# A change to a kernel

A Trainium2 kernel in raw Bass. Each change is traced through the code before it is run; then its result is given, and at the end why.

## The inputs

From the reference program:

~~~python
kernel_name = 'mk_prb_d1_jaxref_r4_c800f6'
_drawn_inputs = setup_inputs
def setup_inputs(seed: int=0):
    np.random.seed(seed)
    _w = jnp.asarray
    def _L0_attn_setup():
        import jax, jax.numpy as jnp
        import numpy as np
        B, S, D = (2, 512, 256)
        N_HEADS, N_KV_HEADS = (16, 4)
        HEAD_DIM = D // N_HEADS
        KV_GROUPS = N_HEADS // N_KV_HEADS
        ROPE_BASE = 10000.0
        def _apply_rope(t, cos, sin):
            t1, t2 = jnp.split(t, 2, axis=-1)
            return jnp.concatenate([t1 * cos - t2 * sin, t1 * sin + t2 * cos], axis=-1)
        key = jax.random.key(seed)
        ks = jax.random.split(key, 5)
        s = 0.02
        return {'x': jax.random.normal(ks[0], (B, S, D), dtype=jnp.float32), 'wq': jax.random.normal(ks[1], (D, D), dtype=jnp.float32) * s, 'wk': jax.random.normal(ks[2], (D, N_KV_HEADS * HEAD_DIM), dtype=jnp.float32) * s, 'wv': jax.random.normal(ks[3], (D, N_KV_HEADS * HEAD_DIM), dtype=jnp.float32) * s, 'wo': jax.random.normal(ks[4], (D, D), dtype=jnp.float32) * s}
    _L0_attn_in = _L0_attn_setup()
    def _L0_ffn_setup():
        import jax, jax.numpy as jnp
        import numpy as np
        B, N, D = (4, 512, 256)
        SPARSITY = 0.01
        key = jax.random.key(seed)
        k1, k2, k3 = jax.random.split(key, 3)
        x = jax.random.normal(k1, (B, N, D), dtype=jnp.float32)
        spatial = jax.random.normal(k2, (D, D), dtype=jnp.float32) * 0.02
        freq = jnp.fft.fft(spatial, axis=-1)
        k = int(D * SPARSITY)
        mag = jnp.abs(freq)
        kth = jax.lax.top_k(mag, k)[0][:, -1:]
        w_sparse = jnp.where(mag >= kth, freq, 0.0 + 0j)
        bias = jax.random.normal(k3, (D,), dtype=jnp.float32) * 0.01
        return {'x': x, 'w_freq_real': jnp.real(w_sparse).astype(jnp.float32), 'w_freq_imag': jnp.imag(w_sparse).astype(jnp.float32), 'bias': bias}
    _L0_ffn_in = _L0_ffn_setup()
    _d = {'L0_attn_x': _L0_attn_in['x'], 'L0_attn_wq': _L0_attn_in['wq'], 'L0_attn_wk': _L0_attn_in['wk'], 'L0_attn_wv': _L0_attn_in['wv'], 'L0_attn_wo': _L0_attn_in['wo'], 'L0_ffn_w_freq_real': _L0_ffn_in['w_freq_real'], 'L0_ffn_w_freq_imag': _L0_ffn_in['w_freq_imag'], 'L0_ffn_bias': _L0_ffn_in['bias']}
    _x0 = _d['L0_attn_x']
    _d['L0_attn_x'] = jax.random.normal(jax.random.fold_in(jax.random.key(seed), 1), (2, 2048, 256), dtype=_x0.dtype)
    del _x0
    return _d
def setup_inputs(seed=0):
    import zlib
    import numpy as np
    out = dict(_drawn_inputs(seed))
    spreads = {}
    factors = {'L0_attn_wq': 8.0,
     'L0_attn_wk': 8.0,
     'L0_attn_wv': 8.0,
     'L0_attn_wo': 8.0,
     'L0_ffn_bias': 27.383}
    for name, (base, spread) in spreads.items():
        noise = np.random.default_rng([zlib.crc32(name.encode()), seed]).standard_normal(out[name].shape)
        drawn = base * np.exp(spread * noise) if base else spread * noise
        out[name] = jnp.asarray(drawn.astype(out[name].dtype))
    for name, factor in factors.items():
        out[name] = (out[name] * factor).astype(out[name].dtype)
    return out
~~~

## The kernel

This version passes the check below. Parts that the changes do not touch are left out, as marked.

~~~python
import concourse.bass as bass
from concourse import mybir
from contextlib import ExitStack
def attention_fourier_block(nc, x, wq, wk, wv, wo, w_re, w_im, bias, dft, rope, out):
    fp32 = mybir.dt.float32
    bf16 = mybir.dt.bfloat16
    f32r = mybir.dt.float32r
    ALU = mybir.AluOpType
    ACT = mybir.ActivationFunctionType
    AX = mybir.AxisListType
    P = 128
    NB, SEQ, D = x.shape
    KV = 4
# ... lines 14 to 19 left out
    CH = 512
    CT = CH // P
    NJ = SEQ // CH
    CHUNKS = NB * NJ
    STEPS = CHUNKS * KV
    BTILES = SEQ // P
    ROWS = 3 * HD
    FULL = ROWS + 2
    HALF = 64
    KS = NJ + 2
    XS = 4
    OS = 6
    TWO = OS * CH // D
# ... lines 33 to 35 left out
    LAG = 2
    DEEP = 3
    VW = HD + 1
# ... lines 39 to 45 stand in the diff
    BY_HALF = (0, 2, 1, 3)
    USES = (4, 4, 2, 2)
    PART_ROWS = (0, 0, 1)
# ... lines 49 to 51 left out
    scratch = nc.dram_tensor("parts_scratch", [CHUNKS, 2, D + KD, CH], fp32, kind="Internal").ap()
# ... lines 53 to 68 left out
    UNITS = [units(n // KV % NJ) for n in range(STEPS)]
# ... lines 70 to 77 left out
        return n, g - BEGIN[n]
    A_USES, LAST_OF = [], []
    for n in range(STEPS):
# ... lines 81 to 88 stand in the diff
        since = at - late
        if since < 4:
            return None
# ... lines 92 to 94 left out
    def schedule():
        pe, act, dve, pool, dma = [], 0.0, 0.0, [], []
        now, mode, half = 0.0, "", [0.0, 0.0]
        ring = [0.0] * len(OPENING)
# ... lines 99 to 113 stand in the diff
                for cc in range(CHUNKS - 1) for h in range(2) for kind, i in (("e", 0), ("e2", 0), ("e3", 0), ("e3", 1))]
        normed = {}
        on_at = {}
# ... lines 117 to 119 left out
        def add_pool(ready, rank, job):
            nonlocal asked
            asked += 1
            pool_jobs.append((ready, rank, asked, job))
        def run_pool(until):
            nonlocal pool_free
            while pool_jobs:
                at = max(pool_free, min(e[0] for e in pool_jobs))
# ... lines 128 to 133 left out
                pool_free = at + took
# ... lines 135 to 161 left out
        def issue_dma(ready, job):
# ... lines 163 to 166 left out
            sp_free = start + count * (0.62 if job[0] in ("shift", "store") else 0.45)
# ... lines 168 to 180 left out
            elif job[0] == "out":
                outs[job[1], job[2]] = landed
                if job[2] == 1 and job[1] + NJ < CHUNKS:
                    waiting_x.append((landed, job[1] + NJ))
# ... lines 185 to 190 left out
        def run_dma():
# ... lines 192 to 201 left out
            for e in list(waiting_x):
                if e[0] <= now:
                    waiting_x.remove(e)
# ... lines 205 to 350 left out
        def do_stage():
            job = stage.pop(0)
            took = {"t": 0.45, "qk": 1.75, "v": 1.0}[job[0]]
            stage.insert(0, job)
            ready = stage_ready()
            stage.pop(0)
            end = full("full", took, ready)
            pe.append(job)
            if job[0] == "t":
                take(job, on_act(end, 0.53))
                if job[2] == 1:
                    xnT_at[job[1]] = act + 0.1
            elif job[0] == "qk":
# ... lines 364 to 370 stand in the diff
                take(job, on_act(end, 0.32))
        def do_back():
            job = back[0]
# ... lines 374 to 385 left out
            else:
                end = full("full", 1.8, ready)
                take(job, on_act(end, 0.32, adds.get((cc, h - 1, job[3]) if h else (cc - 1, 1, job[3]), 0.0)))
                e3_at[cc, h, job[3]] = end
                for k, e in enumerate(pool_jobs):
# ... lines 391 to 397 stand in the diff
            for t in range(2):
                add_pool(0.0, 2.0, ("ones", slot, t))
        while next_v < TOTAL or back or ahead < CT:
            if late is None and next_a == len(A_USES) and not stage and not back:
# ... lines 402 to 430 left out
            else:
                first = min(ready.values())
                assert first < big, (ready, next_b, next_v, next_a, stage[:1], back[:1])
# ... lines 434 to 441 left out
        run_pool(now)
        return pe, pool, dma, bank, seq_a, late
    PE_ORDER, POOL_ORDER, DMA_ORDER, BANK, SEQ_A, LATE = schedule()
# ... lines 445 to 450 stand in the diff
            n, u = where(job[1])
            if u == 0:
# ... lines 453 to 459 left out
        elif job[0] not in ("a", "x3"):
# ... lines 461 to 465 left out
    def back_job(e):
        return SEQ_A.index(("e", e // 2, e % 2))
# ... lines 468 to 474 left out
    with ctx:
# ... lines 476 to 483 left out
        k_st = sb("k_st", [P, KS, KV, CH], f32r)
# ... lines 485 to 501 left out
        sin_sb = sb("sin_sb", [P, SEQ], fp32)
# ... lines 503 to 509 left out
        ident = sb("ident", [P, P], fp32)
# ... lines 511 to 517 left out
        bn = sb("bn", [P, CHUNKS * CT, 6], fp32)
        stat = sb("stat", [P, CHUNKS * CT, 2], fp32)
        var = sb("var", [P, CHUNKS * CT], fp32)
        std = sb("std", [P, CHUNKS * CT], fp32)
        rstd = sb("rstd", [P, CHUNKS * CT], fp32)
        tmp = sb("tmp", [P, CHUNKS * CT], fp32)
        tmp2 = sb("tmp2", [P, CHUNKS * CT], fp32)
        pmax = sb("pmax", [P, R, CT, NJ], fp32)
# ... lines 526 to 528 left out
        rl = sb("rl", [P, 2, NH], fp32)
        psA = pb("psA", [P, 4, 512], fp32)
        psS = pb("psS", [P, RING, 512], fp32)
# ... lines 532 to 538 stand in the diff
            "psO_zeroed",
            "bank_full", "bank_free", "a_full", "a_free", "pv_done", "o_copied", "diag_masked",
            "smax_ready", "spart_ready", "spartT_ready", "shift_in_0", "shift_in_1",
            "rl_ready", "o_normed", "out_ready", "out_stored",
            "end_turned", "end_rl", "end_normed", "end_back", "end_copied", "end_full", "end_added")}
        x_in = [sem(f"x_in{c}") for c in range(NJ)]
        stored = (S["stored_0"], S["stored_1"])
        q_in = [sem(f"q_in{n}") for n in range(2 * KV)]
        k_in = [sem(f"k_in{cc}") for cc in range(CHUNKS)]
# ... lines 548 to 559 left out
        def slot_of(cc):
            return cc % KS
        def q_loads(n):
            return n // (2 * KV) + (0 if n % (2 * KV) in (2, 3) else 1)
        def xt(cc, i):
            return cc % NJ * CT + i
        def key_slot(n, tile):
# ... lines 567 to 573 stand in the diff
            return sum(4 for k in range(m % 2, m, 2))
        def diags_upto(g):
            return sum(1 for k in range(g) if diag_of(k) is not None)
# ... lines 577 to 582 left out
        def _(sp):
            def store(m):
                if m in FIRST:
                    sp.wait_ge(S["first_parts"], 2 * FIRST.index(m) + 2)
                else:
                    sp.wait_ge(S["parts_done"], 2 * turned_by_pool(m) + 2)
                cc = m // 3
                w = KV if m % 3 == 0 else 2 * KV
                at = D if m % 3 == 0 else (m % 3 - 1) * P
                for half in range(2):
                    for part in range(2):
                        rows = scratch[cc, part, at:at + w * HD, :].rearrange("(h m n) s -> m h n s", m=2, n=N8)
# ... lines 595 to 601 stand in the diff
                    for row, part in enumerate(KEY_ROWS):
                        sp.dma_start(k_st[t * HALF + row * HD:t * HALF + (row + 1) * HD, slot_of(cc), :, :].bitcast(fp32),
                                     scratch[cc, part, D:D + KD, :].rearrange("(g d) s -> d g s", g=KV)).then_inc(k_in[cc], 16)
            def load_q(n, t):
                cc, g = n // KV, n % KV
                m = 3 * cc + 1 + t
                sp.wait_ge(stored[m % 2], 16 * (stores_before(m) + 4))
                if n >= 2 * KV:
                    sp.wait_ge(S["pv_done"], BEGIN[n - 2 * KV + 1])
                at = slice(t * P + 2 * g * HD, t * P + 2 * (g + 1) * HD)
                for row, part in enumerate(PART_ROWS):
                    sp.dma_start(q_st[t * HALF + row * HD:t * HALF + (row + 1) * HD, n % (2 * KV), :, :].bitcast(fp32),
                                 scratch[cc, part, at, :].rearrange("(h d) s -> d h s", d=HD)).then_inc(q_in[n % (2 * KV)], 16)
            def load_first_q(t, rest):
                m = 1 + t
                sp.wait_ge(stored[m % 2], 16 * (stores_before(m) + 4))
                steps = slice(1, KV) if rest else slice(0, 1)
                at = slice(t * P + 2 * HD, (t + 1) * P) if rest else slice(t * P, t * P + 2 * HD)
                for row, part in enumerate(PART_ROWS):
                    sp.dma_start(q_st[t * HALF + row * HD:t * HALF + (row + 1) * HD, steps, :, :].rearrange("d g r s -> d (g r) s").bitcast(fp32),
                                 scratch[0, part, at, :].rearrange("(h d) s -> d h s", d=HD)).then_inc(q_in[1 if rest else 0], 16)
            def load_shift(n):
                sp.wait_ge(S["spartT_ready"], n + 1)
                for t in range(2):
                    rows = q_st[t * HALF + ROWS:t * HALF + FULL, n % (2 * KV), :, :].bitcast(fp32)
                    rows = rows.rearrange("o r (i k s) -> o (r i) k s", i=CT, k=CT)
                    for k in range(CT):
                        sp.dma_start(rows[:, :, k, :], spartT[32 * k + 16 * t:32 * k + 16 * (t + 1), n % 2, :]).then_inc(shift_in[n % 2], 16)
            def store_out(cc, h):
                sp.wait_ge(S["out_ready"], CT * cc + 2 * h + 2)
                sp.dma_start(out_v[:, CT * cc + 2 * h:CT * cc + 2 * h + 2, :], x_sb[:, xt(cc, 2 * h):xt(cc, 2 * h) + 2, :]).then_inc(S["out_stored"], 16)
            for m in range(2):
                sp.dma_start(rope_sb[:, m, 0:CT, :], rope[m, 0:CH, :].rearrange("(t p) n -> p t n", p=P)).then_inc(S["rope_in"], 16)
            for i in range(CT):
                sp.dma_start(x_sb[:, i:i + 1, :], x_v[:, i:i + 1, :]).then_inc(x_in[0], 16)
            sp.dma_start(wq_raw, wq.rearrange("(c p) n -> p c n", p=P)).then_inc(S["wqk_in"], 16)
            sp.dma_start(wk_raw, wk.rearrange("(c p) n -> p c n", p=P)).then_inc(S["wqk_in"], 16)
            sp.dma_start(wf[:, 0], w_re.rearrange("(c p) n -> p c n", p=P)).then_inc(S["dft_in"], 16)
            sp.dma_start(wf[:, 1], w_im.rearrange("(c p) n -> p c n", p=P)).then_inc(S["dft_in"], 16)
            sp.dma_start(dft_sb, dft.rearrange("m (c p) n -> p m c n", p=P)).then_inc(S["dft_in"], 16)
            for m in range(2):
                sp.dma_start(rope_sb[:, m, CT:BTILES, :], rope[m, CH:SEQ, :].rearrange("(p t) n -> p t n", p=P)).then_inc(S["rest_in"], 16)
            sp.dma_start(w_sb[:, :, VC0:VC0 + KD], wv.rearrange("(c p) n -> p c n", p=P)).then_inc(S["wv_in"], 16)
            for c in range(1, NJ):
                sp.dma_start(x_sb[:, c * CT:(c + 1) * CT, :], x_v[:, c * CT:(c + 1) * CT, :]).then_inc(x_in[c], 16)
            sp.dma_start(bias_sb[:, :], bias.rearrange("(a n) -> a n", a=1).broadcast_to([P, D])).then_inc(S["bias_in"], 16)
            sp.dma_start(wo_sb[:, :, :], wo.rearrange("(c p) n -> p c n", p=P)).then_inc(S["wo_in"], 16)
            sp.dma_start(x_two, x_v[:, BTILES:BTILES + TWO, :]).then_inc(S["x_two_in"], 16)
            sp.dma_start(x_last, x_v[:, BTILES + TWO:2 * BTILES, :]).then_inc(S["x_two_in"], 16)
            store(0)
# ... lines 652 to 658 stand in the diff
                if job[0] == "shift":
                    load_shift(job[1])
                elif job[0] == "store":
                    store(job[1])
# ... lines 663 to 669 left out
                else:
                    cc = job[1]
                    sp.wait_ge(S["out_stored"], 32 * (cc - NJ + 1))
                    sp.dma_start(x_sb[:, xt(cc, 0):xt(cc, CT), :], x_v[:, CT * cc:CT * (cc + 1), :]).then_inc(x_in[cc % NJ], 16)
            for t in range(CT):
                sp.wait_ge(S["end_added"], t + 1)
                at = CT * (CHUNKS - 1) + t
                sp.dma_start(out_v[:, at:at + 1, :], x_sb[:, xt(CHUNKS - 1, t):xt(CHUNKS - 1, t) + 1, :]).then_inc(S["out_stored"], 16)
            sp.wait_ge(S["out_stored"], 32 * (CHUNKS - 1) + 16 * CT)
        @block.gpsimd
        def _(pool):
            def half(t):
# ... lines 682 to 688 stand in the diff
                                    pattern=[[-1, P]], channel_multiplier=1).then_inc(S["ident_ready"], 1)
            nc.gpsimd.memset(mask_l[:, :, :], 0.0).then_inc(S["const_ready"], 1)
            nc.gpsimd.memset(mask_r[:, :, :], 0.0).then_inc(S["const_ready"], 1)
            nc.gpsimd.memset(v_sb[:, :, :, :], 0.0).then_inc(S["const_ready"], 1)
            pool.wait_ge(S["const_ready"], 3)
            nc.gpsimd.memset(v_sb[:, :, :, HD:HD + 1], 1.0).then_inc(S["const_ready"], 1)
            pool.wait_ge(S["const_ready"], 4)
            for t in range(2):
                made = 4 + 6 * t
                nc.gpsimd.affine_select(out=mask_l[half(t), 0, :], in_=mask_l[half(t), 0, :], compare_op=ALU.not_equal, fill=1.0, base=0,
                                        pattern=[[-1, P]], channel_multiplier=1).then_inc(S["const_ready"], 1)
                nc.gpsimd.affine_select(out=mask_l[half(t), 1, 0:P - 1], in_=mask_l[half(t), 1, 0:P - 1], compare_op=ALU.not_equal, fill=1.0, base=HALF,
                                        pattern=[[-1, P - 1]], channel_multiplier=1).then_inc(S["const_ready"], 1)
                for h in range(2):
                    nc.gpsimd.affine_select(out=mask_r[half(t), h, :], in_=mask_r[half(t), h, :], compare_op=ALU.is_ge, fill=NEG, base=0,
                                            pattern=[[-1, HALF]], channel_multiplier=1).then_inc(S["const_ready"], 1)
                pool.wait_ge(S["const_ready"], made + 4)
                nc.gpsimd.affine_select(out=mask_l[half(t), 1, 0:HALF], in_=mask_l[half(t), 1, 0:HALF], compare_op=ALU.not_equal, fill=1.0, base=-(HALF - 1),
                                        pattern=[[0, HALF]], channel_multiplier=1).then_inc(S["const_ready"], 1)
                nc.gpsimd.affine_select(out=mask_r[half(t), 1, :], in_=mask_r[half(t), 1, :], compare_op=ALU.not_equal, fill=NEG, base=-(HALF - 1),
                                        pattern=[[0, HALF]], channel_multiplier=1).then_inc(S["const_ready"], 1)
                pool.wait_ge(S["const_ready"], made + 6)
            def normalise(cc):
                pool.wait_ge(x_in[cc % NJ], 16 * (cc // NJ + (CT if cc % NJ == 0 else 1)))
# ... lines 713 to 727 left out
            def rotate(m, s):
                span = slice(m // 3 % NJ * CH, (m // 3 % NJ + 1) * CH)
                base, made = 4 * turned_by_pool(m), 2 * turned_by_pool(m)
                other = parts[:, m % 2, 1, :].bitcast(fp32)
                if s == 0:
                    pool.wait_ge(S["bank_free"], BANK["qk", m] + 1)
                    if made > 0:
                        pool.wait_ge(S["parts_done"], made)
                    nc.gpsimd.tensor_tensor(turn[:, :], qc[:, m % 2, :], cos_sb[:, span], ALU.mult).then_inc(S["turn_done"], 1)
                elif s == 1:
                    pool.wait_ge(S["turn_done"], base + 1)
                    pool.wait_ge(stored[m % 2], 16 * stores_before(m))
                    nc.gpsimd.tensor_tensor(other[0:HALF, :], qc[HALF:P, m % 2, :], sin_sb[HALF:P, span], ALU.mult).then_inc(S["turn_done"], 1)
                    pool.wait_ge(S["turn_done"], base + 2)
                elif s == 2:
                    pool.wait_ge(S["turn_done"], base + 2)
                    nc.gpsimd.tensor_tensor(other[HALF:P, :], qc[0:HALF, m % 2, :], sin_sb[0:HALF, span], ALU.mult).then_inc(S["turn_done"], 1)
                    pool.wait_ge(S["turn_done"], base + 3)
                elif s == 3:
                    pool.wait_ge(S["turn_done"], base + 3)
                    nc.gpsimd.tensor_tensor(turn[:, :], turn[:, :], other, ALU.add).then_inc(S["turn_done"], 1)
                elif s == 4:
                    pool.wait_ge(S["turn_done"], base + 4)
                    nc.gpsimd.tensor_copy(parts[:, m % 2, 0, :], turn[:, :]).then_inc(S["parts_done"], 1)
                else:
                    pool.wait_ge(S["parts_done"], made + 1)
                    nc.gpsimd.tensor_tensor(parts[:, m % 2, 1, :], turn[:, :], parts[:, m % 2, 0, :].bitcast(fp32), ALU.subtract).then_inc(S["parts_done"], 1)
# ... lines 755 to 768 left out
            def done_by(job, masks, adds, biases):
                if job[0] == "mask":
                    return S["diag_masked"], masks
                if job[0] == "add":
                    return S["out_ready"], adds
                if job[0] == "bias":
                    return S["bias_added"], biases
# ... lines 776 to 782 stand in the diff
            pool.wait_ge(S["xn_first"], CT)
            repeat = rope_sb[:, :, CT:BTILES, :].rearrange("p m t (o n) -> p m t o n", o=1)
            nc.gpsimd.tensor_copy(rep_cos, repeat[:, 0].broadcast_to([P, BTILES - CT, P // N8, N8])).then_inc(S["rest_ready"], 1)
            for to, span in ((rep_sin, slice(0, 2 * CT)), (rep_sin_rest, slice(2 * CT, 3 * CT))):
                source = repeat[:, 1, span].broadcast_to([P, span.stop - span.start, P // N8 // 2, N8])
# ... lines 788 to 801 stand in the diff
                    masks += 1
                elif job[0] == "add":
                    add_out(job[1], job[2], job[3])
                    adds += 1
                elif job[0] == "bias":
                    add_bias(job[1])
                    biases += 1
                elif job[0] == "n":
                    normalise(job[1])
                elif job[0] == "ones":
                    ones_rows(job[1], job[2])
                else:
                    rotate(job[1], job[2])
                before = job
        @block.scalar
        def _(act):
            def tables(m, k):
                act.wait_ge(S["bank_full"], BANK["rope", m, k] + 1)
                bank = psS[:, BANK["rope", m, k] % RING, :]
                to = (cos_sb, sin_sb)[m]
                if k == 0:
                    nc.scalar.activation(to[:, 0:CH], bank, ACT.Copy).then_inc(S["bank_free"], 1)
                else:
                    rest = to[:, CH:SEQ].rearrange("p (s t) -> p t s", t=BTILES - CT)[:, (k - 1) * CT:k * CT, :]
                    bank = bank.rearrange("p (t s) -> p t s", t=CT)
                    nc.scalar.activation(rest, bank, ACT.Copy).then_inc(S["bank_free"], 1)
            def copy_xnT(cc, c):
                act.wait_ge(S["bank_full"], BANK["t", cc, c] + 1)
                if cc == XS - 1 and c == 0:
                    act.wait_ge(S["bn_ready"], CHUNKS * CT)
                if cc >= XS and c == 0:
                    act.wait_ge(S["bank_full"], BANK["e3", cc - XS, 1, 1] + 1)
                nc.scalar.activation(xnT[:, cc % XS, c, :], psS[:, BANK["t", cc, c] % RING, :], ACT.Copy).then_inc(S["bank_free"], 1)
            def copy_qk(m):
                act.wait_ge(S["bank_full"], BANK["qk", m] + 1)
                if m - 2 in FIRST:
                    act.wait_ge(S["first_turn"], 3 * FIRST.index(m - 2) + 3)
                elif m >= 2:
                    act.wait_ge(S["turn_done"], 4 * turned_by_pool(m - 2) + 3)
                nc.scalar.activation(qc[:, m % 2, :], psS[:, BANK["qk", m] % RING, :], ACT.Copy).then_inc(S["bank_free"], 1)
            def copy_v(cc):
                act.wait_ge(S["bank_full"], BANK["v", cc] + 1)
                if cc < KS:
                    act.wait_ge(S["const_ready"], 4)
                else:
                    act.wait_ge(S["pv_done"], chunk_begin(NJ))
                to = v_sb[:, slot_of(cc) * CT:(slot_of(cc) + 1) * CT, :, 0:HD].rearrange("p t g d -> p (t g) d")
                nc.scalar.activation(to, psS[:, BANK["v", cc] % RING, 0:CT * KD].rearrange("p (t d) -> p t d", d=HD), ACT.Copy).then_inc(S["bank_free"], 1)
            def copy_onT(cc, h):
                act.wait_ge(S["bank_full"], BANK["e2", cc, h] + 1)
                before = ("e3", cc, 0, 1) if h == 1 else ("e3", cc - 1, 1, 1)
                if before in BANK:
                    act.wait_ge(S["bank_full"], BANK[before] + 1)
                nc.scalar.activation(o_nT[:, :, :].rearrange("p i n -> p (i n)"), psS[:, BANK["e2", cc, h] % RING, :], ACT.Copy).then_inc(S["bank_free"], 1)
            def copy_e3(cc, h, i):
# ... lines 857 to 859 left out
                nc.scalar.activation(e3_sb[:, i, :], psS[:, BANK["e3", cc, h, i] % RING, 0:D], ACT.Copy).then_inc(S["bank_free"], 1)
            def roots(lo, hi, k):
                act.wait_ge(S["var_ready"], k + 1)
                nc.scalar.activation(std[:, lo:hi], var[:, lo:hi], ACT.Sqrt).then_inc(S["std_ready"], 1)
            def exps(g, k):
                n, u = where(g)
                _, s0, count, _ = UNITS[n][u]
                hp, w = R // count, CH - s0
# ... lines 868 to 872 left out
                nc.scalar.activation(prob[:, g % DEEP, r0:r0 + hp, s0:CH],
                                     bank_at(bank)[:, 0:hp * w].rearrange("p (h s) -> p h s", h=hp), ACT.Exp).then_inc(S["bank_free"], 1)
            def copy_sums(n):
# ... lines 876 to 878 left out
                if n == 0:
                    act.wait_ge(S["bn_ready"], CHUNKS * CT)
                nc.scalar.activation(oraw[:, n % OS, :], psO[:, :], ACT.Copy).then_inc(S["o_copied"], 1)
            def copy_first(m, c):
# ... lines 883 to 888 stand in the diff
            copy_xnT(0, 0)
            copy_xnT(0, 1)
            roots(CT, 2 * CT, 1)
            copy_qk(0)
# ... lines 893 to 915 stand in the diff
                    copy_sums(job[1])
                elif job[0] == "t":
                    copy_xnT(job[1], job[2])
                elif job[0] == "qk":
                    copy_qk(job[1])
                elif job[0] == "v":
                    copy_v(job[1])
# ... lines 923 to 926 left out
            for t in range(CT):
                act.wait_ge(S["end_back"], t + 1)
                if t >= 2:
                    act.wait_ge(S["end_full"], t - 1)
                else:
                    act.wait_ge(S["bank_full"], BANK["e3", CHUNKS - 2, 1, 1] + 1)
# ... lines 933 to 939 stand in the diff
                            dve.wait_ge(x_in[t // CT], 16 * CT if t == 0 else 16)
                        rows = x_sb[:, t, :]
                    else:
                        if t == BTILES:
# ... lines 944 to 949 stand in the diff
                dve.wait_ge(S["stat_ready"], hi)
                nc.vector.tensor_scalar(var[:, lo:hi], stat[:, lo:hi, 1], EPS, None, ALU.add).then_inc(S["var_ready"], 1)
            def newton(lo, hi, k):
                bt = slice(lo, hi)
# ... lines 954 to 963 left out
            def rotate(m):
                dve.wait_ge(S["bank_free"], BANK["qk", m] + 1)
                span = slice(m // 3 * CH, (m // 3 + 1) * CH)
                k = FIRST.index(m)
                if k > 0:
                    dve.wait_ge(S["first_parts"], 2 * k)
                nc.vector.tensor_tensor(turn_0[0:HALF, 1, :], qc[HALF:P, m % 2, :], sin_sb[HALF:P, span], ALU.mult).then_inc(S["first_turn"], 1)
                nc.vector.tensor_tensor(turn_0[HALF:P, 1, :], qc[0:HALF, m % 2, :], sin_sb[0:HALF, span], ALU.mult).then_inc(S["first_turn"], 1)
                nc.vector.tensor_tensor(turn_0[:, 0, :], qc[:, m % 2, :], cos_sb[:, span], ALU.mult).then_inc(S["first_turn"], 1)
                dve.wait_ge(S["first_turn"], 3 * k + 3)
                nc.vector.tensor_tensor(turn_0[:, 0, :], turn_0[:, 0, :], turn_0[:, 1, :], ALU.add).then_inc(S["first_sum"], 1)
                dve.wait_ge(S["first_sum"], k + 1)
                if m >= 2:
                    dve.wait_ge(stored[m % 2], 16 * stores_before(m))
                nc.vector.tensor_copy(parts[:, m % 2, 0, :], turn_0[:, 0, :]).then_inc(S["first_parts"], 1)
                dve.wait_ge(S["first_parts"], 2 * k + 1)
                nc.vector.tensor_tensor(parts[:, m % 2, 1, :], turn_0[:, 0, :], parts[:, m % 2, 0, :].bitcast(fp32), ALU.subtract).then_inc(S["first_parts"], 1)
# ... lines 981 to 1011 left out
            def normalise_out(v):
# ... lines 1013 to 1023 left out
                for i in range(2):
                    o = psA[:, two + i, :].rearrange("p (g r w) -> p g r w", g=KV, r=R)
                    nc.vector.tensor_tensor(o_n[:, i, :].rearrange("p (r g d) -> p g r d", r=R, g=KV), o[:, :, :, 0:HD],
                                            rl[:, i, :].rearrange("p (g r o) -> p g r o", g=KV, o=1).broadcast_to([P, KV, R, HD]),
                                            ALU.mult).then_inc(S["o_normed"] if i == 0 else S["a_free"], 1)
            def spread(m):
                source = rope_sb[:, m, 0:CT, :].rearrange("p t (o n) -> p t o n", o=1).broadcast_to([P, CT, P // N8 // 2, N8])
                for h in range(2):
                    to = rep_first[:, m, :, h * N8:(h + 1) * N8, :]
                    if m == 1 and h == 1:
                        nc.vector.tensor_scalar(to, source, -1.0, None, ALU.mult).then_inc(S["rep_ready"], 1)
                    else:
                        nc.vector.tensor_copy(to, source).then_inc(S["rep_ready"], 1)
            def normalise(cc):
                for i in range(CT):
                    t = CT * cc + i
                    nc.vector.tensor_scalar(xn[:, i, :], x_sb[:, t, :], stat[:, t, 0:1], rstd[:, t:t + 1], ALU.subtract, ALU.mult).then_inc(S["xn_first"], 1)
            nc.vector.memset(psO[:, :], 0.0).then_inc(S["psO_zeroed"], 1)
# ... lines 1042 to 1048 stand in the diff
                    for twice in range(2):
                        at = KC0 + m * HALF + twice * 32
                        nc.vector.tensor_copy(w_sb[:, c, at:at + 32].rearrange("p (g n) -> p g n", g=KV),
                                              wk_raw[:, c, :].rearrange("p (g m n) -> p m g n", m=2, n=N8)[:, m]).then_inc(S["w_ready"], 1)
            for c in range(KC):
                for t in range(2):
                    for m in range(2):
                        nc.vector.tensor_scalar(w_sb[:, c, QC0 + t * P + m * HALF:QC0 + t * P + (m + 1) * HALF].rearrange("p (g r n) -> p g r n", g=KV, r=2),
                                                wq_raw[:, c, t * P:(t + 1) * P].rearrange("p (r g m n) -> p m g r n", g=KV, m=2, n=N8)[:, m],
                                                float(HD) ** -0.5, None, ALU.mult).then_inc(S["w_ready"], 1)
# ... lines 1059 to 1077 stand in the diff
                else:
                    reduce(v)
                    if v in LAST_USE:
                        n = LAST_USE.index(v)
                        shift(n, v)
            for t in range(CT):
# ... lines 1084 to 1091 left out
                else:
                    dve.wait_ge(S["bank_full"], BANK["e2", CHUNKS - 2, 1] + 1)
                o = end_turn_bank(t).rearrange("p (g r w) -> p g r w", g=KV, r=R)
                nc.vector.tensor_tensor(o_n[:, t % 2, :].rearrange("p (r g d) -> p g r d", r=R, g=KV), o[:, :, :, 0:HD],
                                        rl[:, t % 2, :].rearrange("p (g r o) -> p g r o", g=KV, o=1).broadcast_to([P, KV, R, HD]), ALU.mult).then_inc(S["end_normed"], 1)
            for t in range(CT):
                dve.wait_ge(S["end_full"], t + 1)
                if t == 0:
                    dve.wait_ge(S["bias_added"], CHUNKS)
# ... lines 1101 to 1103 left out
        def _(pe):
# ... lines 1105 to 1113 left out
            def slot_free(v):
                if v >= 2:
                    pe.wait_ge(S["a_free"], v - 1)
                else:
                    pe.wait_ge(S["m_copied"], KC)
                return 2 * (v % 2)
            def tables(m, k):
                bank = bank_of(("rope", m, k))
                for i in range(CT):
                    last = nc.tensor.transpose(bank[:, i * P:(i + 1) * P], tile_of(m, k * CT + i).rearrange("p h n -> p (h n)"), ident[:, :])
                last.then_inc(S["bank_full"], 1)
# ... lines 1125 to 1133 left out
            def project_qk(m):
                cc = m // 3
                pe.wait_ge(S["bank_free"], BANK["t", cc, 1] + 1)
                bank = bank_of(("qk", m))
                for c in range(KC):
                    last = mm(bank, w_sb[:, c, block_cols(m)], xnT[:, cc % XS, c, :], start=(c == 0), stop=(c == KC - 1))
                last.then_inc(S["bank_full"], 1)
            def project_v(cc):
                bank = bank_of(("v", cc))
                for i in range(CT):
                    for c in range(KC):
                        last = mm(bank[:, i * KD:(i + 1) * KD], xnT[:, cc % XS, c, i * P:(i + 1) * P], w_sb[:, c, VC0:VC0 + KD], start=(c == 0), stop=(c == KC - 1))
                last.then_inc(S["bank_full"], 1)
            def a_use(v, o):
# ... lines 1148 to 1161 left out
                lo = (heads[o * per] // 2) * HALF
# ... lines 1163 to 1196 left out
            def scores(g, k):
# ... lines 1198 to 1203 left out
                for h in range(hp):
                    r = BY_HALF[k] if hp == 1 else k * hp + h
                    lo = (r // 2) * HALF
# ... lines 1207 to 1225 left out
            def dft_first(m):
                for c in range(KC):
# ... lines 1228 to 1231 left out
                    last.then_inc(S["dft_first"], 1)
# ... lines 1233 to 1256 left out
            pe.wait_ge(S["ident_ready"], 2)
            def warm(count):
                for _ in range(count):
                    mm(psA[:, 3, 0:P], ident[:, :], ident[:, :], start=True, stop=True)
            warm(WARM[0])
            pe.wait_ge(S["rep_ready"], 4)
            tables(0, 0)
            tables(1, 0)
# ... lines 1265 to 1267 left out
            pe.wait_ge(S["w_ready"], 4 * KC)
            project_qk(0)
            pe.wait_ge(S["w_ready"], 8 * KC)
            project_qk(1)
# ... lines 1272 to 1289 stand in the diff
                    for d in range(KC):
# ... lines 1291 to 1298 stand in the diff
                if job[0] == "b":
                    scores(job[1], job[2])
                elif job[0] == "a":
# ... lines 1302 to 1306 left out
                elif job[0] == "qk":
                    project_qk(job[1])
                elif job[0] == "v":
                    project_v(job[1])
# ... lines 1311 to 1353 left out
~~~

## The check

Each version is built for the chip and then run in the instruction-level simulator with its race detector on. The run must end, and the outputs must be finite and agree with the reference within bounds. A version can fail by a data race, a semaphore race, a deadlock, NaN or inf, wrong values, a read of memory that it has not written, or a refusal by the build. The simulator fills memory that was never written with NaN and refuses most reads of bytes that still belong to an earlier tile. The race detector takes semaphore waits and drains, with what follows from them, as order. Queue order serves between TensorE's matmuls and transposes, except in the row-tile case below; on another engine it does not order a compute instruction's write after an earlier compute instruction's read, whatever the distance. It also counts as data races, when nothing orders them, two engines on one PSUM bank and 32-partition quadrant, reads included; two matmuls from different row tiles of one tiling mode into one bank and quadrant; and two Pool instructions in which different Q7 cores both read or both write the same 16 partitions, the cores being counted from each operand's start partition. A wait on an engine's compute instruction covers its earlier compute instructions. Most reads of SBUF or PSUM bytes last written under another tensor's name are refused, padding included.

## Change 1, to the kernel above

~~~diff
--- before.py
+++ after.py
@@ -39,7 +39,6 @@
     GW = 32
     NEG = -1.0e30
     WARM = (10, 20)
-    NEWTON_AT = 4
     EPS = 1e-5
     QC0, KC0, VC0 = 0, D, D + P
     WCOLS = D + P + KD
@@ -81,8 +80,8 @@
         A_USES += [("a", n, m, use) for m, use in enumerate(a_uses(n // KV % NJ))]
         LAST_OF.append(A_USES[-1])
     OPENING = [("rope", 0, 0), ("rope", 1, 0), ("t", 0, 0), ("t", 0, 1), ("qk", 0), ("qk", 1), ("rope", 0, 1), ("rope", 1, 1)]
-    OPENING += [("qk", 2), ("t", 1, 0), ("t", 1, 1), ("rope", 0, 2), ("rope", 1, 2), ("rope", 0, 3), ("rope", 1, 3)]
-    OPENING += [("qk", 3), ("v", 0), ("qk", 4), ("v", 1)]
+    OPENING += [("t", 1, 0), ("t", 1, 1), ("qk", 2)]
+    OPENING += [("rope", 0, 2), ("rope", 1, 2), ("rope", 0, 3), ("rope", 1, 3), ("qk", 3), ("qk", 4), ("v", 0)]
     def turn_before(at, late):
         if late is None or at < late:
             return at - RING
@@ -99,15 +98,15 @@
         bank, slots, seq_a = {}, [], []
         exp_at, mask_at, pv_at, copied, shifted = {}, {}, [], [], {}
         next_b, next_v, next_a, a_part = (0, 0), 0, 0, 1
-        pool_free, sp_free, dma_free = -8.0, 1.0, 2.0
+        pool_free, sp_free, dma_free = -6.0, 1.0, 1.0
         pool_jobs, dma_jobs = [], []
         k_ready = {}
-        q_ready, xnT_at, x_at = {n: 0.0 for n in range(KV)}, {0: 0.0, 1: 0.0}, {c: 6.0 for c in range(NJ)}
-        xn_at, e3_at, turned, adds, outs = {}, {}, {}, {}, {}
-        qc_at, parts_at, stored = {3: -8.0, 4: -1.0}, {2: 0.0}, {1: 0.0, 2: 0.0}
+        q_ready, xnT_at, x_at = {n: 0.0 for n in range(KV)}, {0: 0.0, 1: 0.0}, {c: 18.0 for c in range(NJ)}
+        xn_at, e3_at, turned, adds, outs = {}, {}, {3: -8.0}, {}, {}
+        qc_at, parts_at, stored = {4: -8.0}, {3: -6.0}, {2: -4.0, 3: 0.0}
         aside_at, beside, asked = 0.0, 0, 0
-        started, loads, waiting_x, norms = {3}, [], [], set()
-        stage = [("qk", 5)]
+        started, loads, waiting_x, norms = {4}, [], [], set()
+        stage = [("qk", 5), ("v", 1)]
         stage += [("t", cc, c) if kind == "t" else (("qk", 3 * cc + c) if kind == "qk" else ("v", cc))
                  for cc in range(2, CHUNKS) for kind, c in (("t", 0), ("t", 1), ("qk", 0), ("qk", 1), ("qk", 2), ("v", 0))]
         back = [("e", cc, h) if kind == "e" else (("e2", cc, h) if kind == "e2" else ("e3", cc, h, i))
@@ -364,7 +363,7 @@
                 m = job[1]
                 take(job, on_act(end, 0.53, turned.get(m - 2, 0.0) if m >= 5 else 0.0))
                 qc_at[m] = act + 0.1
-                if m - 1 in parts_at or m == 3:
+                if m - 1 in parts_at:
                     started.add(m)
                     add_pool(act + 0.1, 1.0, ("r", m, 0))
             else:
@@ -391,7 +390,7 @@
                     if e[3] == ("bias", cc):
                         pool_jobs[k] = (e[0], 0.6) + e[2:]
                 add_pool(act + 0.1, 0.7, ("add", cc, h, job[3]))
-        add_pool(-8.0, 1.0, ("r", 3, 0))
+        add_pool(-6.0, 1.0, ("r", 4, 0))
         for cc in range(2):
             add_pool(0.0, 2.5, ("bias", cc))
         for slot in range(2, KS):
@@ -445,6 +444,8 @@
     for k, job in enumerate(OPENING):
         BANK[job] = k
     LAST_USE = [SEQ_A.index(use) for use in LAST_OF]
+    ROOTS_JOB = next(job for job in PE_ORDER if job[0] == "b")
+    ROOTS_BACK = next(job[1] for job in PE_ORDER[PE_ORDER.index(ROOTS_JOB):] if job[0] == "a") + 2
     ACT_ORDER, waiting = [], []
     for job in PE_ORDER:
         if job[0] == "pv":
@@ -532,7 +533,7 @@
         psO = pb("psO", [P, 512], fp32)
         S = {name: sem(name) for name in (
             "wqk_in", "wv_in", "rope_in", "rest_in", "dft_in", "bias_in", "wo_in", "x_two_in",
-            "ident_ready", "const_ready", "ones_ready", "rep_ready", "rest_ready", "negated", "w_ready", "dft_first", "t_copied", "dft_second", "m_copied",
+            "ident_ready", "const_ready", "ones_ready", "ones_first", "rep_ready", "rest_ready", "negated", "w_ready", "dft_first", "t_copied", "dft_second", "m_copied",
             "bn_ready", "stat_ready", "var_ready", "std_ready", "newton",
             "xn_first", "xn_ready", "bias_added",
             "first_turn", "first_sum", "first_parts", "turn_done", "parts_done", "stored_0", "stored_1",
@@ -567,7 +568,7 @@
             return slot_of(n // KV // NJ * NJ + tile // CT)
         def block_cols(m):
             return slice(KC0, KC0 + P) if m % 3 == 0 else slice(QC0 + (m % 3 - 1) * P, QC0 + (m % 3) * P)
-        FIRST = (0, 1, 2)
+        FIRST = (0, 1, 2, 3)
         def turned_by_pool(m):
             return m - len(FIRST)
         def stores_before(m):
@@ -595,7 +596,10 @@
                         sp.dma_start(rows[half], parts[half * HALF:half * HALF + w * N8, m % 2, part, :].bitcast(fp32)).then_inc(stored[m % 2], 16)
             def load_k(cc):
                 sp.wait_ge(stored[3 * cc % 2], 16 * (stores_before(3 * cc) + 4))
-                sp.wait_ge(S["ones_ready"], 2 * (slot_of(cc) + 1))
+                if slot_of(cc) < 2:
+                    sp.wait_ge(S["ones_first"], 2 * (slot_of(cc) + 1))
+                else:
+                    sp.wait_ge(S["ones_ready"], 2 * (slot_of(cc) - 1))
                 if cc >= KS:
                     sp.wait_ge(S["pv_done"], chunk_begin(NJ))
                 for t in range(2):
@@ -652,7 +656,10 @@
             store(1)
             load_k(0)
             store(2)
-            for rest in (False, True):
+            load_first_q(0, False)
+            load_first_q(1, False)
+            store(3)
+            for rest in (True,):
                 for t in range(2):
                     load_first_q(t, rest)
             for job in DMA_ORDER:
@@ -682,7 +689,7 @@
                 return slice(t * HALF, (t + 1) * HALF)
             def ones_rows(slot, t):
                 nc.gpsimd.memset(k_st[t * HALF + 32:(t + 1) * HALF, slot, :, :].bitcast(fp32), -1.0).then_inc(S["ones_ready"], 1)
-                pool.wait_ge(S["ones_ready"], 2 * slot + t + 1)
+                pool.wait_ge(S["ones_ready"], 2 * (slot - 2) + t + 1)
             nc.gpsimd.memset(ident[:, :], 0.0).then_inc(S["ident_ready"], 1)
             pool.wait_ge(S["ident_ready"], 1)
             nc.gpsimd.affine_select(out=ident[:, :], in_=ident[:, :], compare_op=ALU.not_equal, fill=1.0, base=0,
@@ -776,7 +783,7 @@
                 if job[0] == "n":
                     return S["xn_ready"], CT * (job[1] - 1)
                 if job[0] == "ones":
-                    return S["ones_ready"], 2 * job[1] + job[2] + 1
+                    return S["ones_ready"], 2 * (job[1] - 2) + job[2] + 1
                 m, s = job[1], job[2]
                 return (S["turn_done"], 4 * turned_by_pool(m) + s + 1) if s < 4 else (S["parts_done"], 2 * turned_by_pool(m) + s - 3)
             pool.wait_ge(S["rest_in"], 32)
@@ -788,14 +795,10 @@
                 nc.gpsimd.tensor_copy(to[:, :, 0:N8, :], source).then_inc(S["rest_ready"], 1)
                 nc.gpsimd.tensor_scalar(to[:, :, N8:2 * N8, :], source, -1.0, None, ALU.mult).then_inc(S["rest_ready"], 1)
             pool.wait_ge(S["rest_ready"], 5)
-            for t in range(2):
-                ones_rows(0, t)
-            for t in range(2):
-                ones_rows(1, t)
             pool.wait_ge(S["first_parts"], 2 * len(FIRST))
-            before, masks, adds, biases = ("ones", 1, 1), 0, 0, 0
+            before, masks, adds, biases = ("start",), 0, 0, 0
             for job in POOL_ORDER:
-                if job[0] == "ones" or (job[0] == "r" and job[2] in (1, 2)):
+                if before[0] != "start" and (job[0] == "ones" or (job[0] == "r" and job[2] in (1, 2))):
                     pool.wait_ge(*done_by(before, masks, adds, biases))
                 if job[0] == "mask":
                     mask_diag(job[1])
@@ -883,6 +886,13 @@
                 act.wait_ge(S["dft_first"], 2 * m + c + 1)
                 nc.scalar.activation(tT[:, m, c, :], psA[:, 2 * m + c, 0:D], ACT.Copy,
                                      scale=(1.0 if m == 0 else -1.0) / D).then_inc(S["t_copied"], 1)
+            def ones_rows(slot, t):
+                half = slice(t * HALF + 32, (t + 1) * HALF)
+                nc.scalar.activation(k_st[half, slot, :, :].rearrange("p g s -> p (g s)"), ident[half, 0:1].broadcast_to([32, KV * CH]), ACT.Copy,
+                                     scale=0.0, bias=-1.0).then_inc(S["ones_first"], 1)
+            act.wait_ge(S["ident_ready"], 2)
+            ones_rows(0, 0)
+            ones_rows(0, 1)
             roots(0, CT, 0)
             tables(0, 0)
             tables(1, 0)
@@ -893,23 +903,24 @@
             copy_qk(1)
             tables(0, 1)
             tables(1, 1)
-            copy_qk(2)
             copy_xnT(1, 0)
             copy_xnT(1, 1)
+            copy_qk(2)
+            for k in range(2, NJ):
+                tables(0, k)
+                tables(1, k)
             for m in range(2):
-                tables(0, 2 + m)
-                tables(1, 2 + m)
                 for c in range(KC):
                     copy_first(m, c)
-            copy_qk(3)
-            copy_v(0)
+                copy_qk(3 + m)
+                ones_rows(1, m)
             for c in range(KC):
                 act.wait_ge(S["dft_second"], c + 1)
                 nc.scalar.activation(m_sb[:, c, :], psA[:, c, 0:D], ACT.Copy).then_inc(S["m_copied"], 1)
-            copy_qk(4)
-            copy_v(1)
-            roots(2 * CT, CHUNKS * CT, 2)
+            copy_v(0)
             for job in ACT_ORDER:
+                if job == ROOTS_JOB:
+                    roots(2 * CT, CHUNKS * CT, 2)
                 if job[0] == "b":
                     exps(job[1], job[2])
                 elif job[0] == "sums":
@@ -933,7 +944,7 @@
                 nc.scalar.activation(o_nT[:, t % 2, :], end_back_bank(t), ACT.Copy).then_inc(S["end_copied"], 1)
         @block.vector
         def _(dve):
-            def moments(lo, hi, k):
+            def sample(lo, hi):
                 for t in range(lo, hi):
                     if t < BTILES:
                         if t % CT == 0:
@@ -944,6 +955,7 @@
                             dve.wait_ge(S["x_two_in"], 32)
                         rows = x_two[:, t - BTILES, :] if t < BTILES + TWO else x_last[:, t - BTILES - TWO, :]
                     nc.vector.bn_stats(bn[:, t, :], rows).then_inc(S["bn_ready"], 1)
+            def moments(lo, hi):
                 dve.wait_ge(S["bn_ready"], hi)
                 for t in range(lo, hi):
                     nc.vector.bn_aggr(stat[:, t, :], bn[:, t, :]).then_inc(S["stat_ready"], 1)
@@ -1042,7 +1054,8 @@
             dve.wait_ge(S["rope_in"], 32)
             spread(0)
             spread(1)
-            moments(0, CT, 0)
+            sample(0, CT)
+            moments(0, CT)
             dve.wait_ge(S["wqk_in"], 32)
             for c in range(KC):
                 for m in range(2):
@@ -1059,19 +1072,22 @@
             newton(0, CT, 0)
             dve.wait_ge(S["newton"], 5)
             normalise(0)
-            moments(CT, 2 * CT, 1)
+            sample(CT, 2 * CT)
+            moments(CT, 2 * CT)
             dve.wait_ge(S["dft_in"], 48)
             nc.vector.tensor_scalar(wf[:, 2], wf[:, 0], -1.0, None, ALU.mult).then_inc(S["negated"], 1)
             newton(CT, 2 * CT, 1)
             dve.wait_ge(S["newton"], 10)
             dve.wait_ge(S["bank_full"], BANK["t", 0, 1] + 1)
             normalise(1)
-            rotate(0)
-            rotate(1)
-            rotate(2)
-            moments(2 * CT, CHUNKS * CT, 2)
+            for m in FIRST:
+                rotate(m)
+            sample(2 * CT, 6 * CT)
             for v in range(len(SEQ_A)):
-                if v == NEWTON_AT:
+                if v == LAST_USE[0] + 1:
+                    sample(6 * CT, CHUNKS * CT)
+                    moments(2 * CT, CHUNKS * CT)
+                if v == ROOTS_BACK:
                     newton(2 * CT, CHUNKS * CT, 2)
                 if SEQ_A[v][0] == "e":
                     normalise_out(v)
@@ -1272,18 +1288,17 @@
             pe.wait_ge(S["rest_ready"], 5)
             tables(0, 1)
             tables(1, 1)
-            project_qk(2)
             to_xnT(1, 0)
             to_xnT(1, 1)
+            project_qk(2)
+            for k in range(2, NJ):
+                tables(0, k)
+                tables(1, k)
             pe.wait_ge(S["dft_in"], 48)
             pe.wait_ge(S["negated"], 1)
             for m in range(2):
-                tables(0, 2 + m)
-                tables(1, 2 + m)
                 dft_first(m)
-            project_qk(3)
-            pe.wait_ge(S["wv_in"], 16)
-            project_v(0)
+                project_qk(3 + m)
             pe.wait_ge(S["t_copied"], 4)
             for c in range(KC):
                 for m in range(2):
@@ -1291,8 +1306,8 @@
                         last = mm(psA[:, c, 0:D], tT[:, m, d, c * P:(c + 1) * P], dft_sb[:, m, d, :],
                                   start=(m == 0 and d == 0), stop=(m == 1 and d == KC - 1))
                 last.then_inc(S["dft_second"], 1)
-            project_qk(4)
-            project_v(1)
+            pe.wait_ge(S["wv_in"], 16)
+            project_v(0)
             pe.wait_ge(S["const_ready"], 16)
             pe.wait_ge(S["wo_in"], 16)
             for job in PE_ORDER:
~~~

### Trace

**Step 1. Hunks in order.**
- `NEWTON_AT` is removed. `OPENING` goes from 19 to 18 entries: `t 1` before `qk 2`, all rope banks before `qk 3`, and `v 1` moved to `stage`.
- The scheduler's initial state changes (`pool_free`, `x_at` 18, `turned`, `qc_at`, `parts_at`, `stored`, `started`). Pool's first job becomes `("r", 4, 0)`.
- `ROOTS_JOB` and `ROOTS_BACK` are derived from `PE_ORDER`. Semaphore `ones_first` is new. `FIRST` gains 3.
- SP: `load_k` splits its ones wait; `store(3)` is issued by hand between the two first-q groups.
- Pool: the `ones_ready` base shifts by two slots, slots 0 and 1 leave Pool, and `before` starts as `("start",)`.
- ACT: new `ones_rows` writes `k_st` slots 0 and 1, the opening is reordered, and `roots(..., 2)` moves to the first "b" job.
- DVE: `moments` splits into `sample` and `moments`; the last part moves inside the v loop; `rotate` covers four blocks.
- PE: the opening order follows `OPENING`.

**Step 2. Do bank numbers agree across engines?** `OPENING` numbers: rope 0,1; t 2,3; qk0 4; qk1 5; rope 6,7; t1 8,9; qk2 10; rope 11 to 14; qk3 15; qk4 16; v0 17. PE issues `tables(0,1)`, `tables(1,1)`, two `to_xnT`, `project_qk(2)`, four tables, qk3, qk4, v0. ACT copies in that same order, each copy adding one to `bank_free`; its `copy_first` and `ones_rows` calls add none. All three orders match, so `bank_free` of k+1 means copy k.

**Step 3. `rotate(3)` on DVE: are its tables complete?** Its span is columns 512 to 1023. `tables(m, k)` with k of 1 or more writes `"p (s t) -> p t s"` with t = 12, so columns from 512 on interleave k = 1, 2 and 3; all three must be done. The wait is `S["bank_free"], BANK["qk", m] + 1` = 16, beyond the copies of banks 11 to 14. In the old order the k = 3 tables also preceded qk3. The move of all tables ahead of qk3 keeps that.

**Step 4. Buffers around `rotate(3)`.** For `parts[:, 1]`, `stored[1]` must reach 16·`stores_before(3)` = 64, that is `store(1)`. `copy_qk(3)` waits `first_turn` 6, `copy_qk(4)` 9, and in the job loop `copy_qk(5)` takes the FIRST branch with 12. `copy_qk(6)` waits `turn_done` 4·0+3. Pool's `rotate(4)` has base 0 and waits `stored[0]` 128 (`store(0)`, `store(2)`); `rotate(5)` waits `stored[1]` 128, including `store(3)`. `store(4)` waits `parts_done` 2. Pool starts only after `first_parts` 8. The counts fit.

**Step 5. SP order and shared semaphore `stored[1]`.** Could `store(3)` increments meet a wait meant for `store(1)`? The DMA page of the Trainium skill warns that two DMAs in flight on one semaphore can satisfy a wait early. Here `load_first_q(0, False)` waits `stored[1]` 64 on SP before `store(3)` is issued, and `rotate(3)` waits for the same value. The later `load_first_q(0, True)` wait of 64 has therefore already been met. `store(3)` needs `first_parts` 8, which needs `store(1)` and ACT's copy of qk3; neither waits on anything after `store(3)`. No cycle.

**Step 6. `load_k(1)`.** It is not printed by hand and must come from `DMA_ORDER`, while `store(3)` no longer does. Does a schedule path issue it without a scheduled `store(3)`? `stored` now starts with `3: 0.0`, which a scan over `stored` would find; the lines that create key loads are left out (168 to 201). This stays undecided and counts as a risk of a builder assertion or hang. `load_k(1)` itself would wait `stored[1]` 128 and `ones_first` 4, both correct.

**Step 7. ACT `ones_rows`.** Output partitions are 32–63 and 96–127, 2048 elements in one slot; the input is `ident[half, 0:1]` on the same partitions, broadcast. `act.wait_ge(S["ident_ready"], 2)` follows the memset and `affine_select`, so the values are finite and 0·x − 1 = −1. The ScalarE page gives `func(scale * in + bias)` with immediates allowed, and adding a constant runs there; the same `Copy` with a scale is used in `copy_first`. The write covers rows 48 and 49, which the shift rows meet, and rows 32–47, which `load_k` overwrites. Slot 0: SP waits `ones_first` 2, both halves. Slot 1: 4. Slot 2: `ones_ready` 2·1; slot 5: 8. PE reads come after `k_in`, and so after the ones too. Does an early write hit an aliased buffer? Old Pool ones for slots 0 and 1 were held by no PE or DVE consumer of the opening, only by Pool's own constants; the allocations in between are left out.

**Step 8. Pool after the removal.** The first Pool job skips the wait on `before`. Its preceding instructions are closed by `pool.wait_ge(S["rest_ready"], 5)` and `const_ready` 16. Every later "ones" or r1/r2 job still waits by `done_by`; slot 2, t 0 gives 1, slot 5, t 1 gives 8, matching the increments.

**Step 9. Moved statistics: a cycle?** `sample(2*CT, 6*CT)` raises `bn_ready` to 24; the rest, at v = `LAST_USE[0] + 1`, to 32, where `moments` waits. At t = 16 the DVE waits `x_two_in` 32, both DMAs, so tiles 24 to 31 need no new wait. ACT's `roots(…, 2)` waits `var_ready` 3 at the first "b". The DVE reaches that after reducing step 0 and its shift; these need PE "a" jobs that come before the first "b", since scores need the shift. No ACT job after `roots` is needed for them. The buffers that may reuse `x_two` and `x_last` are guarded by `bn_ready` waits of 32 in `copy_sums(0)` and `copy_xnT(3, 0)`.

**Step 10. `ROOTS_BACK`.** The first "a" following that "b" is at index at least `LAST_USE[0] + 1`; plus 2 places `newton` after `moments`, with `std_ready` 3 coming from ACT. PE's `t 2` must stand after a(`ROOTS_BACK` − 1) in its queue, and Pool's normalise must not block a mask that PE needs earlier. `x_at` is raised from 6 to 18 for this; the numeric order is not printed. In the opening, normalised chunk 1 is produced before any `rotate`, so `to_xnT(1, 0)` ahead of `project_qk(2)` forms no cycle.

**Step 11. PE remainder.** `project_qk(3)` waits `bank_free` 10. The DFT second stage overwrites `psA` banks 0 and 1 only after `t_copied` 4. `project_v(0)` keeps its `wv_in` wait, and `v 1` follows it in the queue.

**Step 12. Weighing.** No printed line yields a race, stale value or wrong count. What remains is a hang or assertion from the left-out scheduler, over `load_k(1)` or the place of chunk 2's normalise. The riskiest new access is ACT's write of the ones rows, closed by `sp.wait_ge(S["ones_first"], 2 * (slot_of(cc) + 1))`. The forecast is a pass, with deadlock as the nearest alternative.

Verdict before the run: it passes the check (chance of passing: 70 in 100).

### Result

The version passed the check. It also gave the right result on a Trainium2 chip.

## Why change 1 passed

A near version read memory that it had not written, or went out of bounds:

~~~text
RuntimeError: Attempt to read data for sbuf tensor sin_sb (id: 15) accessed memory that's partially uninitialized
~~~

From that version to this one:

~~~diff
--- before.py
+++ after.py
@@ -81,6 +81,6 @@
         LAST_OF.append(A_USES[-1])
     OPENING = [("rope", 0, 0), ("rope", 1, 0), ("t", 0, 0), ("t", 0, 1), ("qk", 0), ("qk", 1), ("rope", 0, 1), ("rope", 1, 1)]
-    OPENING += [("t", 1, 0), ("t", 1, 1), ("qk", 2), ("qk", 3), ("qk", 4)]
-    OPENING += [("rope", 0, 2), ("rope", 1, 2), ("rope", 0, 3), ("rope", 1, 3), ("v", 0)]
+    OPENING += [("t", 1, 0), ("t", 1, 1), ("qk", 2)]
+    OPENING += [("rope", 0, 2), ("rope", 1, 2), ("rope", 0, 3), ("rope", 1, 3), ("qk", 3), ("qk", 4), ("v", 0)]
     def turn_before(at, late):
         if late is None or at < late:
@@ -102,5 +102,5 @@
         pool_jobs, dma_jobs = [], []
         k_ready = {}
-        q_ready, xnT_at, x_at = {n: 0.0 for n in range(KV)}, {0: 0.0, 1: 0.0}, {c: 6.0 for c in range(NJ)}
+        q_ready, xnT_at, x_at = {n: 0.0 for n in range(KV)}, {0: 0.0, 1: 0.0}, {c: 18.0 for c in range(NJ)}
         xn_at, e3_at, turned, adds, outs = {}, {}, {3: -8.0}, {}, {}
         qc_at, parts_at, stored = {4: -8.0}, {3: -6.0}, {2: -4.0, 3: 0.0}
@@ -907,16 +907,15 @@
             copy_xnT(1, 1)
             copy_qk(2)
-            ones_rows(1, 0)
-            ones_rows(1, 1)
+            for k in range(2, NJ):
+                tables(0, k)
+                tables(1, k)
             for m in range(2):
                 for c in range(KC):
                     copy_first(m, c)
                 copy_qk(3 + m)
+                ones_rows(1, m)
             for c in range(KC):
                 act.wait_ge(S["dft_second"], c + 1)
                 nc.scalar.activation(m_sb[:, c, :], psA[:, c, 0:D], ACT.Copy).then_inc(S["m_copied"], 1)
-            for k in range(2, NJ):
-                tables(0, k)
-                tables(1, k)
             copy_v(0)
             for job in ACT_ORDER:
@@ -1293,4 +1292,7 @@
             to_xnT(1, 1)
             project_qk(2)
+            for k in range(2, NJ):
+                tables(0, k)
+                tables(1, k)
             pe.wait_ge(S["dft_in"], 48)
             pe.wait_ge(S["negated"], 1)
@@ -1305,7 +1307,4 @@
                                   start=(m == 0 and d == 0), stop=(m == 1 and d == KC - 1))
                 last.then_inc(S["dft_second"], 1)
-            for k in range(2, NJ):
-                tables(0, k)
-                tables(1, k)
             pe.wait_ge(S["wv_in"], 16)
             project_v(0)
~~~

The fragile place is `rotate(3)`, which the change puts into DVE's opening by `FIRST = (0, 1, 2, 3)`. Its span is columns 512 to 1023 of `cos_sb` and `sin_sb`. ACT's `tables(m, k)` for k of 1 or more writes through `"p (s t) -> p t s"` with t = 12, four columns of every twelve per k. Any wide span past column 512 therefore needs k = 1, 2 and 3.

The only guard is `dve.wait_ge(S["bank_free"], BANK["qk", m] + 1)`. By the code, that counts copies in `OPENING` order. Here the last four rope banks are 11 to 14 and qk3 is 15, so the wait is for 16 and covers every table.

The near version numbers qk3 as 11 and those rope banks 13 to 16. PE and ACT issue them after the second DFT stage. The wait of 12 then passes with only k = 1 written, and eight columns in twelve of the span are missing. Its message, `sin_sb` "partially uninitialized", fits; the reader is likely the first `tensor_tensor` of `rotate(3)`, which reads `sin_sb[HALF:P, span]`. Deciding rule, from code and message: a semaphore count does not protect copies numbered after it.

In the kernel before the change, all rope banks also preceded qk3.

The trace in hindsight. The forecast was right. Step 3 decided it: it saw the interleaved columns, the need for k = 1, 2 and 3, and the wait of 16 beyond banks 11 to 14. Recounted, one claim is false: step 7 says that the old Pool ones for slots 0 and 1 were held only by Pool's own constants, but they stood behind `pool.wait_ge(S["rest_in"], 32)` and `pool.wait_ge(S["xn_first"], CT)`, and the second count is raised by DVE's `normalise(0)`. ACT now writes those rows without that wait, and the pass shows no harm from it. Steps 6 and 10 left the scheduler open: whether `load_k(1)` follows from the initial `stored`, and where chunk 2's normalise falls. Those lines are left out; the pass settles that neither hangs in the simulator. Step 7's aliasing doubt and step 9's claim that scores need the shift also rest on left-out lines. Step 12 named the ACT ones rows as riskiest, while the near version failed at the place step 3 had closed.

To carry over. When a consumer is moved earlier in an opening sequence guarded by one copy counter, work out which columns it reads, which interleaved writers fill them, and whether the awaited count lies past all of those writers.
